# A change to a kernel

A Trainium2 kernel in Tile for eight cores. Each change is traced through the code before it is run; then its result is given, and at the end why.

## The inputs

From the reference program:

~~~python
kernel_name = 'mk_seq_preln_d1_jaxref_r8_932339'
~~~

The reference program's inputs, by name, type and shape, before any split over the cores:

~~~text
L0_attn_x: bfloat16 [2, 1024, 128]
L0_attn_W_spin: bfloat16 [128, 128]
L0_attn_b_spin: bfloat16 [128]
L0_attn_W_global: bfloat16 [128, 128]
L0_attn_W_J: bfloat16 [128, 128]
L0_attn_beta: bfloat16 [1]
L0_ffn_gate_w: bfloat16 [8, 128]
L0_ffn_w1: bfloat16 [8, 128, 256]
L0_ffn_w2: bfloat16 [8, 256, 128]
L0_ffn_w3: bfloat16 [8, 128, 256]
~~~

## The kernel

This version passes the check below.

~~~python
import math
import concourse.bass as bass
from concourse import mybir
from concourse.libnrt import PhysicalAddress, get_dma_mask_from_physical, logical_to_physical_core_id
ACT = mybir.ActivationFunctionType
ALU = mybir.AluOpType
AX = mybir.AxisListType
ET = mybir.EngineType
BF = mybir.dt.bfloat16
F32 = mybir.dt.float32
I32 = mybir.dt.int32
GROUPS = [list(range(8))]
NK, D, NQ, E, H = 1024, 128, 256, 8, 256
EPS = 1e-5
LIM = 50.0
ORDER = """
bn0 bn1 ag0 bn3 ag1 bn2 ve0 ag3 w2624:0 Tw ag2 bn5 pw0 Bmm ve1 WT bn7 Bs bn6 pw1 ag7 w384:4 Hmm nmr0 Amb ag6 n1_ n0_
Tg ve3 bn4 Hs pw3 nmr1 ag5 betaf w128:0 F0 ag4 n3_ n2_ ve2 xT0 TT pw2 nmr3 w576:1 F1 n7_ Amm n6_ GWm SG1 xT1 AT n4_ V0
GW n5_ F3 ST00 sq sk0 F2 xT3 ST10 xT2 EX00 NR MF nm V1 EX10 ST01 mf fl ST11 sk1 EX01 SG2 PV00 sg w256:3 PV01 EX11 IF
rec0 PV10 fd0 PV11 th0 rec1 rs0 fd1 b20 th1 a20 LOAD v20 rs1 p20 b21 a21 n20 v21 w3648:0 T20 p21 x2T0 w704:0 U100 n21
L0 U300 si00 mx0 T21 U101 df0 x2T1 U102 tg0 mk0 hs00 L1 U113 dn0 rc0 U110 mx1 si01 wg0 m300 df1 U112 e10 mk1 G00 tg1
e20 si02 G01 dn1 e30 U103 gm00 si12 U111 rc1 wn0 U301 wg1 gm01 si03 D00 G10 hs01 y00 G11 gm10 U302 si10 m301 U303 gs11
m302 U311 U310 si11 gm11 D02 hs11 m303 D01 U312 hs10 y01 U313 m311 m312 D03 si13 hs13 o0 D12 m310 D11 m313 D10 e11 D13
e21 e31 o1
""".split()
BANK = dict(
    item.split("=")
    for item in """
Bp=1 Tp=0 Hp=2 Gp=4 tp0=5 tp1=6 tp2=4 tp3=2 Ap=3 ST00=5 ST01=1 ST10=6 ST11=4 nrm=3 V0=1 V1=2 gw=7 mfp=7 sgp=0 zp0=5
xp0=7 lp0=2 gb00=2 gb01=1 h100=6 h300=1 yq0=2 h101=4 h301=5 Y=4 h102=5 h302=1 h103=4 h303=5 zp1=3 xp1=0 lp1=3 gb10=0
gb11=4 h110=6 h310=0 h111=3 h311=6 h112=0 h312=1 h113=7 h313=3
""".split()
)
ON = dict(
    item.split("=")
    for item in """
gm11=ACT m300=POOL m301=POOL m310=ACT m311=POOL m313=ACT mf=DVE n0=ACT n3=ACT n6=ACT raw00=1 sg=ACT sk1=DVE xT0=DVE
xT1=DVE xT2=DVE xT3=DVE
""".split()
)
FREE_BANKS = "0123"
def input_shard_spec():
    return {"L0_attn_x": ("core_a", None, None)}
def kernel(tc, ins, outs):
    nc = tc.nc
    PE, DVE, SC, PL, SP = nc.tensor, nc.vector, nc.scalar, nc.gpsimd, nc.sync
    ENG = {"DVE": DVE, "ACT": SC, "POOL": PL}
    x = ins["L0_attn_x"][0]
    out = outs[0]
    with (
        tc.tile_pool(name="sb", bufs=1) as cp,
        tc.tile_pool(name="ps", bufs=1, space=bass.MemoryType.PSUM) as pp,
    ):
        def sb(name, shape, dt=F32):
            return cp.tile(shape, dt, name=name)
        xr = x.rearrange("(c p t) d -> c p t d", c=4, p=128)
        xo = x.rearrange("(c t p) d -> c p t d", c=4, p=128)
        xb = sb("xb", [128, 8, D], BF)
        for arm in tc.SwitchCoreId([ET.SP], n=128):
            own = arm.logical % 4
            for c in range(4):
                SP.dma_start(out=xb[:, 2 * c : 2 * c + 2, :], in_=(xr if c else xo)[(own + c) % 4])
        W = sb("W", [128, D], BF)
        Wg = sb("Wg", [128, D], BF)
        WJ = sb("WJ", [128, D], BF)
        bcol = sb("bcol", [128, 1], BF)
        beta = sb("beta", [128, 1], BF)
        gw = sb("gw", [8, D], BF)
        w1 = sb("w1", [128, E, H], BF)
        w3 = sb("w3", [128, E, H], BF)
        w2 = sb("w2", [128, E, 2, D], BF)
        SP.dma_start(out=bcol[:], in_=ins["L0_attn_b_spin"].rearrange("(p o) -> p o", o=1))
        SP.dma_start(out=Wg[:], in_=ins["L0_attn_W_global"][:, :])
        SP.dma_start(out=gw[:], in_=ins["L0_ffn_gate_w"][:, :])
        SP.dma_start(out=beta[:], in_=ins["L0_attn_beta"].rearrange("(o p) -> o p", o=1).to_broadcast([128, 1]))
        SP.dma_start(out=w1[:], in_=ins["L0_ffn_w1"].rearrange("e d h -> d e h"))
        SP.dma_start(out=w3[:], in_=ins["L0_ffn_w3"].rearrange("e d h -> d e h"))
        SP.dma_start(out=w2[:], in_=ins["L0_ffn_w2"].rearrange("e (p c) d -> p e c d", c=2))
        ones = sb("ones", [128, 512], BF)
        ident = sb("ident", [128, 128], BF)
        nident = sb("nident", [128, 128], BF)
        ident2 = sb("ident2", [128, 128], BF)
        scratch = sb("scratch", [128, 1])
        epst = sb("epst", [128, 1])
        nhalf = sb("nhalf", [128, 2])
        ybuf = nc.dram_tensor("ybuf", [8, 2, 128, D], BF)
        osb = sb("osb", [128, 2, D], BF)
        st, mv, ve, rstd, nmr = sb("st", [128, 8, 6]), sb("mv", [128, 8, 2]), sb("ve", [128, 8]), sb("rstd", [128, 8]), sb("nmr", [128, 8])
        xn = sb("xn", [128, 8, D], BF)
        xnT = sb("xnT", [128, NK], BF)
        sk = sb("sk", [128, 8, D + 1], BF)
        AT = sb("AT", [128, NQ], BF)
        sq = sb("sq", [128, NQ], BF)
        nmax = sb("nmax", [128, 1])
        flag = sb("flag", [128, 1], I32)
        Bs, Hs, WT = sb("Bs", [128, D], BF), sb("Hs", [128, D], BF), sb("WT", [128, D], BF)
        TT = sb("TT", [128, D + 8], BF)
        WgT, gwT = TT[:, 0:D], TT[:, D : D + 8]
        GW = sb("GW", [128, D], BF)
        betaf = sb("betaf", [128, 1])
        mx, mxb = sb("mx", [128, 2, 2]), sb("mxb", [128, 2], BF)
        PT = sb("PT", [128, 2, 8, 128], BF)
        mf = sb("mf", [128, 1], BF)
        sg = sb("sg", [128, 2, D])
        h, th, fld = sb("h", [128, 2, D]), sb("th", [128, 2, D]), sb("fld", [128, 2, D])
        rden = sb("rden", [128, 2])
        st2, mv2, ve2, rs2 = sb("st2", [128, 2, 6]), sb("mv2", [128, 2, 2]), sb("ve2", [128, 2]), sb("rs2", [128, 2])
        x2 = sb("x2", [128, 2, D], BF)
        x2T = sb("x2T", [128, 2, 128], BF)
        sl = sb("sl", [128, 2, 4, 4, 128], BF)
        hh = sb("hh", [128, 2, 4, 4, 128], BF)
        h3s = sb("h3s", [128, 2, 4, 4, 128], BF)
        top, df, tg, dn, ee, mk = (sb(n, [128, 2, 8]) for n in ("top", "df", "tg", "dn", "ee", "mk"))
        es = sb("es", [128, 2])
        wgt = sb("wgt", [128, 2, 8], BF)
        wgn = sb("wgn", [128, 2, 8])
        xg = sb("xg", [128, 2, E, 128], BF)
        gs = sb("gs", [128, 2, E, 128], BF)
        acc = sb("acc", [128, 2, D])
        live = {}
        def ps(name, shape=(128, 512), dt=F32):
            if name not in live:
                live[name] = pp.tile(list(shape), dt, tag=f"bank{BANK[name]}", name=name)
            return live[name]
        def evac(name, dst, src, scale=1.0):
            if ON.get(name, "ACT") == "ACT":
                SC.activation(out=dst, in_=src, func=ACT.Copy, scale=scale)
            elif scale == 1.0:
                DVE.tensor_copy(out=dst, in_=src)
            else:
                DVE.tensor_scalar(out=dst, in0=src, scalar1=scale, scalar2=None, op0=ALU.mult)
        stages = {}
        def stage(name):
            def put(fn):
                stages[name] = fn
                return fn
            return put
        def filler(cols, bank):
            wt = pp.tile([128, 512], F32, tag=f"bank{bank}", name="warm")
            while cols > 0:
                PE.matmul(wt[:, 0 : min(512, cols)], lhsT=ones[:, 0:128], rhs=ones[:, 0 : min(512, cols)], start=True, stop=True)
                cols -= 512
        def q4(ap):
            return ap.rearrange("p (f q) -> p f q", f=4)
        @stage("Bmm")
        def _():
            PE.matmul(ps("Bp")[:, 0:D], lhsT=WJ[:], rhs=W[:], start=True, stop=True)
        @stage("Bs")
        def _():
            evac("Bs", Bs[:], ps("Bp")[:, 0:D])
        @stage("Tw")
        def _():
            PE.transpose(ps("Tp", [128, D], BF)[:], W[:], ident[:])
        @stage("WT")
        def _():
            evac("WT", WT[:], ps("Tp")[:])
        @stage("Hmm")
        def _():
            PE.matmul(ps("Hp", [128, D])[:], lhsT=W[:], rhs=Bs[:], start=True, stop=True)
        @stage("Hs")
        def _():
            evac("Hs", Hs[:], ps("Hp")[:])
        @stage("Tg")
        def _():
            gp = ps("Gp", [128, D + 8], BF)
            PE.transpose(gp[:, 0:D], Wg[:], ident[:])
            PE.transpose(gp[:, D : D + 8], gw[:], ident[0:8, 0:8])
        @stage("TT")
        def _():
            evac("TT", TT[:], ps("Gp")[:])
        @stage("GWm")
        def _():
            PE.matmul(ps("gw", [128, D])[:], lhsT=W[:], rhs=WgT, start=True, stop=True)
        @stage("GW")
        def _():
            evac("GW", GW[:], ps("gw")[:])
        @stage("betaf")
        def _():
            SC.activation(out=betaf[:], in_=beta[:], func=ACT.Copy)
        def ln1(t):
            @stage(f"bn{t}")
            def _():
                DVE.bn_stats(out=st[:, t, :], in_=xb[:, t, :])
            @stage(f"ag{t}")
            def _():
                DVE.bn_aggr(out=mv[:, t, :], in_=st[:, t, :])
            @stage(f"n{t}_")
            def _():
                on = ON.get(f"n{t}", "DVE")
                if on == "ACT":
                    SC.activation(
                        out=xn[:, t, :], in_=xb[:, t, :], func=ACT.Identity, scale=rstd[:, t : t + 1],
                        bias=nmr[:, t : t + 1],
                    )
                else:
                    ENG[on].tensor_scalar(
                        out=xn[:, t, :], in0=xb[:, t, :], scalar1=mv[:, t, 0:1], scalar2=rstd[:, t : t + 1],
                        op0=ALU.subtract, op1=ALU.mult,
                    )
        def ln1_pair(c):
            s2 = slice(2 * c, 2 * c + 2)
            @stage(f"ve{c}")
            def _():
                DVE.tensor_scalar(out=ve[:, s2], in0=mv[:, s2, 1], scalar1=EPS, scalar2=None, op0=ALU.add)
            @stage(f"pw{c}")
            def _():
                PL.tensor_tensor(out=rstd[:, s2], in0=ve[:, s2], in1=nhalf[:], op=ALU.pow)
            @stage(f"nmr{c}")
            def _():
                DVE.scalar_tensor_tensor(
                    out=nmr[:, s2], in0=mv[:, s2, 0], scalar=-1.0, in1=rstd[:, s2], op0=ALU.mult, op1=ALU.mult
                )
            @stage(f"F{c}")
            def _():
                tp = ps(f"tp{c}", [128, 2 * D], BF)
                for i in range(2):
                    PE.transpose(tp[:, i * D : (i + 1) * D], xn[:, 2 * c + i, :], ident[:])
            @stage(f"xT{c}")
            def _():
                evac(f"xT{c}", xnT[:, c * 256 : (c + 1) * 256], ps(f"tp{c}")[:])
        for t in range(8):
            ln1(t)
        for c in range(4):
            ln1_pair(c)
        @stage("Amb")
        def _():
            PE.matmul(ps("Ap", [128, NQ])[:], lhsT=Bs[:], rhs=bcol[:].to_broadcast([128, NQ]), start=True, stop=False)
        @stage("Amm")
        def _():
            PE.matmul(ps("Ap")[:], lhsT=Hs[:], rhs=xnT[:, 0:NQ], start=False, stop=True)
        @stage("AT")
        def _():
            evac("AT", AT[:], ps("Ap")[:], scale=1.0 / math.sqrt(D))
        @stage("sq")
        def _():
            ENG[ON.get("sq", "DVE")].tensor_tensor(out=sq[:], in0=AT[:], in1=AT[:], op=ALU.mult)
        @stage("NR")
        def _():
            PE.matmul(ps("nrm", [128, NQ])[:], lhsT=ones[:, 0:128], rhs=sq[:], start=True, stop=True)
        @stage("nm")
        def _():
            DVE.tensor_reduce(out=nmax[:], in_=ps("nrm")[:], axis=AX.X, op=ALU.max)
        @stage("fl")
        def _():
            DVE.tensor_scalar(out=flag[:], in0=nmax[:], scalar1=LIM * LIM / D, scalar2=None, op0=ALU.is_gt)
        def scoresT(bank, t, b, stop):
            for i in range(4):
                kt = 4 * b + i
                PE.matmul(
                    bank[:, i * 128 : (i + 1) * 128], lhsT=xnT[:, kt * 128 : (kt + 1) * 128],
                    rhs=AT[:, t * 128 : (t + 1) * 128], start=(i == 0), stop=(stop and i == 3), skip_group_check=True,
                )
        def expo(bank, t, b):
            SC.activation(out=PT[:, t, 4 * b : 4 * b + 4, :], in_=q4(bank[:]), func=ACT.Exp)
        def pv(zp, t, b):
            for kt in range(4 * b, 4 * b + 4):
                PE.matmul(zp[:], lhsT=PT[:, t, kt, :], rhs=sk[:, kt, :], start=(kt == 0), stop=(kt == 7))
        def attention(t):
            for b in range(2):
                stages[f"ST{t}{b}"] = lambda t=t, b=b: scoresT(ps(f"ST{t}{b}"), t, b, True)
                stages[f"EX{t}{b}"] = lambda t=t, b=b: expo(ps(f"ST{t}{b}"), t, b)
                stages[f"PV{t}{b}"] = lambda t=t, b=b: pv(ps(f"zp{t}", [128, D + 1]), t, b)
            @stage(f"rec{t}")
            def _():
                DVE.reciprocal(out=rden[:, t : t + 1], in_=ps(f"zp{t}")[:, D : D + 1])
            @stage(f"fd{t}")
            def _():
                DVE.scalar_tensor_tensor(
                    out=fld[:, t, :], in0=ps(f"zp{t}")[:, 0:D], scalar=rden[:, t : t + 1], in1=sg[:, t, :],
                    op0=ALU.mult, op1=ALU.add,
                )
            @stage(f"th{t}")
            def _():
                SC.activation(out=th[:, t, :], in_=fld[:, t, :], func=ACT.Tanh, scale=betaf[:])
            @stage(f"rs{t}")
            def _():
                DVE.tensor_tensor(out=h[:, t, :], in0=th[:, t, :], in1=xb[:, t, :], op=ALU.add)
            @stage(f"b2{t}")
            def _():
                DVE.bn_stats(out=st2[:, t, :], in_=h[:, t, :])
            @stage(f"a2{t}")
            def _():
                DVE.bn_aggr(out=mv2[:, t, :], in_=st2[:, t, :])
            @stage(f"v2{t}")
            def _():
                DVE.tensor_scalar(out=ve2[:, t : t + 1], in0=mv2[:, t, 1:2], scalar1=EPS, scalar2=None, op0=ALU.add)
            @stage(f"p2{t}")
            def _():
                PL.tensor_tensor(out=rs2[:, t : t + 1], in0=ve2[:, t : t + 1], in1=nhalf[:, 0:1], op=ALU.pow)
            @stage(f"n2{t}")
            def _():
                DVE.tensor_scalar(
                    out=x2[:, t, :], in0=h[:, t, :], scalar1=mv2[:, t, 0:1], scalar2=rs2[:, t : t + 1],
                    op0=ALU.subtract, op1=ALU.mult,
                )
            @stage(f"T2{t}")
            def _():
                PE.transpose(ps(f"xp{t}", [128, 128], BF)[:], x2[:, t, :], ident[:])
            @stage(f"x2T{t}")
            def _():
                if ON.get(f"x2T{t}", "DVE") == "DVE":
                    DVE.tensor_copy(out=x2T[:, t, :], in_=ps(f"xp{t}")[:])
                else:
                    SC.activation(out=x2T[:, t, :], in_=ps(f"xp{t}")[:], func=ACT.Copy)
        for t in range(2):
            attention(t)
        def values(g):
            @stage(f"V{g}")
            def _():
                vp = ps(f"V{g}", [128, 4, D])
                for i in range(4):
                    kt = 4 * g + i
                    PE.matmul(vp[:, i, :], lhsT=xnT[:, kt * 128 : (kt + 1) * 128], rhs=WT[:], start=True, stop=True)
            stages[f"sk{g}"] = lambda: evac(f"sk{g}", sk[:, 4 * g : 4 * g + 4, 0:D], ps(f"V{g}")[:])
        for g in range(2):
            values(g)
        @stage("MF")
        def _():
            mp = ps("mfp", [128, 1])
            for kt in range(8):
                PE.matmul(mp[:], lhsT=xn[:, kt, :], rhs=ones[:, 0:1], start=(kt == 0), stop=(kt == 7))
        @stage("mf")
        def _():
            evac("mf", mf[:], ps("mfp")[:], scale=1.0 / NK)
        @stage("SG1")
        def _():
            sp = ps("sgp", [128, 2, D])
            for t in range(2):
                PE.matmul(
                    sp[:, t, :], lhsT=xnT[:, t * 128 : (t + 1) * 128], rhs=WT[:], start=(t == 0), stop=False,
                    skip_group_check=True,
                )
                for rhs in (WgT, ident2[:]):
                    PE.matmul(
                        sp[:, t, :], lhsT=bcol[:].to_broadcast([128, 128]), rhs=rhs, start=False, stop=False,
                        skip_group_check=True,
                    )
        @stage("SG2")
        def _():
            sp = ps("sgp")
            for t in range(2):
                PE.matmul(
                    sp[:, t, :], lhsT=mf[:].to_broadcast([128, 128]), rhs=GW[:], start=False, stop=True,
                    skip_group_check=True,
                )
        @stage("sg")
        def _():
            if ON.get("sg", "DVE") == "DVE":
                DVE.tensor_copy(out=sg[:], in_=ps("sgp")[:])
            else:
                SC.activation(out=sg[:], in_=ps("sgp")[:], func=ACT.Copy)
        @stage("LOAD")
        def _():
            SC.activation(out=scratch[:], in_=epst[:], func=ACT.Silu)
        def safe_softmax():
            for t in range(2):
                banks = [pp.tile([128, 512], F32, tag=f"bank{FREE_BANKS[i]}", name="Ss") for i in range(2)]
                for hf in range(2):
                    PE.matmul(
                        banks[hf][:], lhsT=AT[:, t * 128 : (t + 1) * 128], rhs=xnT[:, hf * 512 : (hf + 1) * 512],
                        start=True, stop=True,
                    )
                    DVE.tensor_reduce(out=mx[:, t, hf : hf + 1], in_=banks[hf][:], axis=AX.X, op=ALU.max)
                DVE.tensor_tensor(out=mxb[:, t : t + 1], in0=mx[:, t, 0:1], in1=mx[:, t, 1:2], op=ALU.max)
                for b in range(2):
                    bank = pp.tile([128, 512], F32, tag=f"bank{FREE_BANKS[b]}", name="STs")
                    scoresT(bank, t, b, False)
                    PE.matmul(
                        q4(bank[:]), lhsT=mxb[:, t : t + 1].to_broadcast([128, 128]),
                        rhs=nident[:].unsqueeze(1).to_broadcast([128, 4, 128]), start=False, stop=True,
                        skip_group_check=True,
                    )
                    expo(bank, t, b)
            for b in range(2):
                pv(ps("zp0"), 0, b)
        def router(t):
            @stage(f"L{t}")
            def _():
                PE.matmul(ps(f"lp{t}", [128, 8])[:], lhsT=x2T[:, t, :], rhs=gwT, start=True, stop=True)
            @stage(f"mx{t}")
            def _():
                DVE.max(out=top[:, t, :], in_=ps(f"lp{t}")[:])
            @stage(f"df{t}")
            def _():
                DVE.tensor_scalar(
                    out=df[:, t, :], in0=ps(f"lp{t}")[:], scalar1=top[:, t, 0:1], scalar2=None, op0=ALU.subtract
                )
            @stage(f"mk{t}")
            def _():
                DVE.tensor_scalar(
                    out=mk[:, t, :], in0=ps(f"lp{t}")[:], scalar1=top[:, t, 1:2], scalar2=2.0, op0=ALU.is_ge, op1=ALU.mult
                )
            @stage(f"tg{t}")
            def _():
                SC.activation(out=tg[:, t, :], in_=df[:, t, :], func=ACT.Tanh, scale=0.5)
            @stage(f"dn{t}")
            def _():
                DVE.tensor_scalar(
                    out=dn[:, t, :], in0=tg[:, t, :], scalar1=-1.0, scalar2=1.0, op0=ALU.mult, op1=ALU.add
                )
            @stage(f"rc{t}")
            def _():
                DVE.reciprocal(out=dn[:, t, :], in_=dn[:, t, :])
            @stage(f"wg{t}")
            def _():
                DVE.scalar_tensor_tensor(
                    out=wgt[:, t, :], in0=dn[:, t, :], scalar=0.5, in1=mk[:, t, :], op0=ALU.subtract, op1=ALU.mult
                )
            @stage(f"e1{t}")
            def _():
                DVE.tensor_scalar(
                    out=ee[:, t, :], in0=dn[:, t, :], scalar1=2.0, scalar2=-1.0, op0=ALU.mult, op1=ALU.add
                )
            @stage(f"e2{t}")
            def _():
                DVE.tensor_reduce(out=es[:, t : t + 1], in_=ee[:, t, :], axis=AX.X, op=ALU.add)
            @stage(f"e3{t}")
            def _():
                DVE.reciprocal(out=es[:, t : t + 1], in_=es[:, t : t + 1])
            @stage(f"wn{t}")
            def _():
                DVE.tensor_scalar(out=wgn[:, t, :], in0=wgt[:, t, :], scalar1=es[:, t : t + 1], scalar2=None, op0=ALU.mult)
        raw = [[p for p in range(4) if ON.get(f"raw{t}{p}") == "1"] for t in range(2)]
        first = {}
        def gates(t, g):
            es4 = [e for p in (2 * g, 2 * g + 1) if p not in raw[t] for e in (2 * p, 2 * p + 1)]
            if not es4:
                return
            n = len(es4)
            sl4 = slice(es4[0], es4[0] + n)
            on = ON.get(f"gm{t}{g}", "DVE")
            @stage(f"G{t}{g}")
            def _():
                gb = ps(f"gb{t}{g}", [128, 4, 128])
                for i, e in enumerate(es4):
                    PE.matmul(
                        gb[:, i, :], lhsT=wgt[:, t, e : e + 1].to_broadcast([128, 128]), rhs=ident[:], start=True, stop=True
                    )
            @stage(f"gs{t}{g}")
            def _():
                SC.activation(out=gs[:, t, sl4, :], in_=ps(f"gb{t}{g}")[:, 0:n, :], func=ACT.Copy)
            @stage(f"gm{t}{g}")
            def _():
                (PL if on == "POOL" else DVE).tensor_tensor(
                    out=xg[:, t, sl4, :], in0=ps(f"gb{t}{g}")[:, 0:n, :] if on == "DVE" else gs[:, t, sl4, :],
                    in1=x2T[:, t, :].unsqueeze(1).to_broadcast([128, n, 128]), op=ALU.mult,
                )
        def mm_up(hp, w, t, p, rhs):
            for i in range(2):
                for c in range(2):
                    PE.matmul(hp[:, 2 * i + c, :], lhsT=w[:, 2 * p + i, c::2], rhs=rhs(2 * p + i), start=True, stop=True)
        def pair(t, p):
            on = ON.get(f"m3{t}{p}", "DVE")
            @stage(f"U1{t}{p}")
            def _():
                mm_up(ps(f"h1{t}{p}", [128, 4, 128]), w1, t, p, lambda e: x2T[:, t, :])
            @stage(f"si{t}{p}")
            def _():
                SC.activation(out=sl[:, t, p], in_=ps(f"h1{t}{p}")[:], func=ACT.Silu)
            @stage(f"U3{t}{p}")
            def _():
                mm_up(
                    ps(f"h3{t}{p}", [128, 4, 128]), w3, t, p,
                    (lambda e: x2T[:, t, :]) if p in raw[t] else (lambda e: xg[:, t, e, :]),
                )
            @stage(f"hs{t}{p}")
            def _():
                SC.activation(out=h3s[:, t, p], in_=ps(f"h3{t}{p}")[:], func=ACT.Copy)
            @stage(f"m3{t}{p}")
            def _():
                (PL if on == "POOL" else DVE).tensor_tensor(
                    out=hh[:, t, p], in0=ps(f"h3{t}{p}")[:] if on == "DVE" else h3s[:, t, p], in1=sl[:, t, p], op=ALU.mult
                )
            @stage(f"D{t}{p}")
            def _():
                for i in range(2):
                    for c in range(2):
                        e = 2 * p + i
                        if p in raw[t]:
                            y = ps(f"yq{t}", [128, 4, D])[:, 2 * raw[t].index(p) + i, :]
                            key, start = f"yq{t}", f"yq{t}" not in first
                        else:
                            y = ps("Y", [128, 2, D])[:, t, :]
                            key, start = "Y", "Y" not in first
                        first[key] = True
                        PE.matmul(
                            y, lhsT=hh[:, t, p, 2 * i + c, :], rhs=w2[:, e, c, :], start=start, stop=(c == 1),
                            skip_group_check=True,
                        )
        def gated_sum(t):
            todo = [e for p in raw[t] for e in (2 * p, 2 * p + 1)]
            for i, e in enumerate(todo):
                @stage(f"y{t}{e}")
                def _(i=i, e=e):
                    DVE.scalar_tensor_tensor(
                        out=acc[:, t, :], in0=ps(f"yq{t}")[:, i, :], scalar=wgn[:, t, e : e + 1],
                        in1=acc[:, t, :] if i else h[:, t, :], op0=ALU.mult, op1=ALU.add,
                    )
            @stage(f"o{t}")
            def _():
                DVE.scalar_tensor_tensor(
                    out=osb[:, t, :], in0=ps("Y")[:, t, :], scalar=es[:, t : t + 1],
                    in1=acc[:, t, :] if todo else h[:, t, :], op0=ALU.mult, op1=ALU.add,
                )
        for t in range(2):
            router(t)
            for g in range(2):
                gates(t, g)
            for p in range(4):
                pair(t, p)
            gated_sum(t)
        with tc.manual_schedule(engines={ET.PE, ET.DVE, ET.Activation, ET.Pool}):
            PL.dma_start(out=W[:], in_=ins["L0_attn_W_spin"][:, :])
            PL.dma_start(out=WJ[:], in_=ins["L0_attn_W_J"][:, :])
            DVE.memset(ones[:], 1.0)
            DVE.memset(epst[:], 0.0)
            PL.affine_select(
                out=ident[:], in_=ones[:, 0:128], pattern=[[-1, 128]], compare_op=ALU.is_equal,
                fill=0.0, base=0, channel_multiplier=1,
            )
            SC.activation(out=scratch[:], in_=epst[:], func=ACT.Exp)
            DVE.memset(nhalf[:], -0.5)
            DVE.memset(sk[:, :, D : D + 1], 1.0)
            DVE.tensor_scalar(out=nident[:], in0=ident[:], scalar1=-1.0, scalar2=None, op0=ALU.mult)
            DVE.tensor_scalar(out=ident2[:], in0=ident[:], scalar1=2.0, scalar2=None, op0=ALU.mult)
            for name in ORDER:
                if name == "IF":
                    unsafe = nc.values_load(
                        flag[0:1, 0:1], engines=[ET.PE, ET.DVE, ET.Activation], min_val=0, max_val=1,
                        skip_runtime_bounds_check_because="a comparison gives 0 or 1",
                    )
                    with tc.If(unsafe > 0):
                        safe_softmax()
                elif name[0] == "w" and ":" in name:
                    cols, bank = name[1:].split(":")
                    filler(int(cols), bank)
                else:
                    stages[name]()
        with tc.collective(replica_groups=GROUPS, shared_outs=[ybuf[:, :, :, :]], sems=2) as cc:
            for arm in tc.SwitchCoreId([ET.Pool], n=128):
                rank = arm.logical % 8
                if rank == 0:
                    total = 0
                    for r in range(1, 8):
                        src = logical_to_physical_core_id(arm.logical + r, arm.node_id_4)
                        total += bin(get_dma_mask_from_physical(src, arm.pa.phys)).count("1")
                    cc.wait_entry_barrier(synchronizes=[ybuf[:, :, :, :]])
                    for t in range(2):
                        cc.wait_inc(cc.sems[t], total, acquire=[ybuf[:, t, :, :]])
                else:
                    dst = logical_to_physical_core_id(arm.logical - rank, arm.node_id_4)
                    pa = PhysicalAddress.from_phys(dst, node_id=arm.node_id_4)
                    for t in range(2):
                        cc.remote_dma(
                            ybuf[rank, t, :, :], osb[:, t, :], remote_sem=cc.sems[t], pid=pa.pnc,
                            routing_id=pa.rid, dma_engine_mask=get_dma_mask_from_physical(arm.pa.phys, dst),
                        )
        orow = out.rearrange("b n d -> (b n) d").rearrange("(r t p) d -> r t p d", r=8, p=128)
        for arm in tc.SwitchCoreId([ET.SP], n=128):
            if arm.logical % 8 == 0:
                SP.dma_start(out=orow[0].rearrange("t p d -> p t d"), in_=osb[:])
                for t in range(2):
                    SP.dma_start(out=orow[1:8, t], in_=ybuf[1:8, t, :, :])
~~~

## The check

Each version is built for the chip and then run in the instruction-level simulator with its race detector on. The run must end, and the outputs must be finite and agree with the reference within bounds. A version can fail by a data race, a semaphore race, a deadlock, NaN or inf, wrong values, a read of memory that it has not written, or a refusal by the build. The simulator fills memory that was never written with NaN and refuses most reads of bytes that still belong to an earlier tile. Tile gives a tile its slot at its first write; tiles of one tag take their slots in the order in which the code first writes them, while other ready work may be reordered; a deadlock over slots is found when the kernel is built. The race detector takes semaphore waits and drains, with what follows from them, as order. Queue order serves between TensorE's matmuls and transposes, except in the row-tile case below; on another engine it does not order a compute instruction's write after an earlier compute instruction's read, whatever the distance. It also counts as data races, when nothing orders them, two engines on one PSUM bank and 32-partition quadrant, reads included; two matmuls from different row tiles of one tiling mode into one bank and quadrant; and two Pool instructions in which different Q7 cores both read or both write the same 16 partitions, the cores being counted from each operand's start partition. A wait on an engine's compute instruction covers its earlier compute instructions. Most reads of SBUF or PSUM bytes last written under another tensor's name are refused, padding included.

## Change 1, to the kernel above

~~~diff
--- before.py
+++ after.py
@@ -59,7 +59,7 @@
         for arm in tc.SwitchCoreId([ET.SP], n=128):
             own = arm.logical % 4
             for c in range(4):
-                SP.dma_start(out=xb[:, 2 * c : 2 * c + 2, :], in_=(xr if c else xo)[(own + c) % 4])
+                SP.dma_start(out=xb[:, 2 * c : 2 * c + 2, :], in_=xr[(own + c) % 4])
         W = sb("W", [128, D], BF)
         Wg = sb("Wg", [128, D], BF)
         WJ = sb("WJ", [128, D], BF)
@@ -73,6 +73,9 @@
         SP.dma_start(out=Wg[:], in_=ins["L0_attn_W_global"][:, :])
         SP.dma_start(out=gw[:], in_=ins["L0_ffn_gate_w"][:, :])
         SP.dma_start(out=beta[:], in_=ins["L0_attn_beta"].rearrange("(o p) -> o p", o=1).to_broadcast([128, 1]))
+        xq = sb("xq", [128, 2, D], BF)
+        for arm in tc.SwitchCoreId([ET.SP], n=128):
+            SP.dma_start(out=xq[:], in_=xo[arm.logical % 4])
         SP.dma_start(out=w1[:], in_=ins["L0_ffn_w1"].rearrange("e d h -> d e h"))
         SP.dma_start(out=w3[:], in_=ins["L0_ffn_w3"].rearrange("e d h -> d e h"))
         SP.dma_start(out=w2[:], in_=ins["L0_ffn_w2"].rearrange("e (p c) d -> p e c d", c=2))
@@ -81,6 +84,7 @@
         nident = sb("nident", [128, 128], BF)
         ident2 = sb("ident2", [128, 128], BF)
         scratch = sb("scratch", [128, 1])
+        opened = sb("opened", [128, 1])
         epst = sb("epst", [128, 1])
         nhalf = sb("nhalf", [128, 2])
         ybuf = nc.dram_tensor("ybuf", [8, 2, 128, D], BF)
@@ -88,6 +92,8 @@
         st, mv, ve, rstd, nmr = sb("st", [128, 8, 6]), sb("mv", [128, 8, 2]), sb("ve", [128, 8]), sb("rstd", [128, 8]), sb("nmr", [128, 8])
         xn = sb("xn", [128, 8, D], BF)
         xnT = sb("xnT", [128, NK], BF)
+        xnq = xnT[:, 0:NQ].rearrange("d (t p) -> d p t", t=2)
+        xqT = sb("xqT", [128, 2, 128], BF)
         sk = sb("sk", [128, 8, D + 1], BF)
         AT = sb("AT", [128, NQ], BF)
         sq = sb("sq", [128, NQ], BF)
@@ -227,10 +233,11 @@
             PE.matmul(ps("Ap", [128, NQ])[:], lhsT=Bs[:], rhs=bcol[:].to_broadcast([128, NQ]), start=True, stop=False)
         @stage("Amm")
         def _():
-            PE.matmul(ps("Ap")[:], lhsT=Hs[:], rhs=xnT[:, 0:NQ], start=False, stop=True)
+            PE.matmul(ps("Ap")[:], lhsT=Hs[:], rhs=xnq, start=False, stop=True)
         @stage("AT")
         def _():
             evac("AT", AT[:], ps("Ap")[:], scale=1.0 / math.sqrt(D))
+            PL.tensor_copy(out=xqT[:], in_=xnT[:, 0:NQ].rearrange("d (p t) -> d t p", t=2))
         @stage("sq")
         def _():
             ENG[ON.get("sq", "DVE")].tensor_tensor(out=sq[:], in0=AT[:], in1=AT[:], op=ALU.mult)
@@ -274,7 +281,7 @@
                 SC.activation(out=th[:, t, :], in_=fld[:, t, :], func=ACT.Tanh, scale=betaf[:])
             @stage(f"rs{t}")
             def _():
-                DVE.tensor_tensor(out=h[:, t, :], in0=th[:, t, :], in1=xb[:, t, :], op=ALU.add)
+                DVE.tensor_tensor(out=h[:, t, :], in0=th[:, t, :], in1=xq[:, t, :], op=ALU.add)
             @stage(f"b2{t}")
             def _():
                 DVE.bn_stats(out=st2[:, t, :], in_=h[:, t, :])
@@ -327,7 +334,7 @@
             sp = ps("sgp", [128, 2, D])
             for t in range(2):
                 PE.matmul(
-                    sp[:, t, :], lhsT=xnT[:, t * 128 : (t + 1) * 128], rhs=WT[:], start=(t == 0), stop=False,
+                    sp[:, t, :], lhsT=xqT[:, t, :], rhs=WT[:], start=(t == 0), stop=False,
                     skip_group_check=True,
                 )
                 for rhs in (WgT, ident2[:]):
@@ -521,6 +528,7 @@
             SC.activation(out=scratch[:], in_=epst[:], func=ACT.Exp)
             DVE.memset(nhalf[:], -0.5)
             DVE.memset(sk[:, :, D : D + 1], 1.0)
+            DVE.memset(opened[:], 0.0)
             DVE.tensor_scalar(out=nident[:], in0=ident[:], scalar1=-1.0, scalar2=None, op0=ALU.mult)
             DVE.tensor_scalar(out=ident2[:], in0=ident[:], scalar1=2.0, scalar2=None, op0=ALU.mult)
             for name in ORDER:
@@ -536,7 +544,7 @@
                     filler(int(cols), bank)
                 else:
                     stages[name]()
-        with tc.collective(replica_groups=GROUPS, shared_outs=[ybuf[:, :, :, :]], sems=2) as cc:
+        with tc.collective(replica_groups=GROUPS, shared_outs=[ybuf[:, :, :, :], opened[:]], sems=2) as cc:
             for arm in tc.SwitchCoreId([ET.Pool], n=128):
                 rank = arm.logical % 8
                 if rank == 0:
~~~

### Trace

1. Hunks, in the diff's order.
   - The `xb` load uses `xr` for c=0 too, so slots 0 and 1 change row order.
   - New tile `xq` [128, 2, D] BF, loaded on SP from `xo[arm.logical % 4]`.
   - New tile `opened` [128, 1] F32.
   - New view `xnq` over `xnT[:, 0:NQ]`, and new tile `xqT` [128, 2, 128] BF.
   - Stage `Amm` takes `rhs=xnq`; its bank is `Ap`, bank 3.
   - Stage `AT` gains a `PL.tensor_copy` into `xqT`.
   - Stage `rs{t}` reads `xq` in place of `xb`.
   - Stage `SG1` reads `xqT[:, t, :]` as `lhsT`; its bank is `sgp`, bank 0.
   - `DVE.memset(opened[:], 0.0)` is added, and `opened[:]` joins `shared_outs`.
   - `ORDER`, `BANK` and `ON` are not in the diff.

2. The `xb` load. `xr` is `"(c p t) d -> c p t d"` with p=128, and 1024 rows over c=4 and p=128 give t=2. Slot t, partition p of the own chunk now holds chunk row 2p+t. Before the change, `xo` gave row 128t+p. `F0` transposes `xn[:, 0, :]` into columns 0 to 127 of `tp0` and `xn[:, 1, :]` into 128 to 255, and `xT0` copies them. Column 128t+p of `xnT` therefore holds row 2p+t: column 0 is row 0, column 1 is row 2, column 127 is row 254, column 128 is row 1, column 255 is row 255.

3. Do keys and values stay consistent? `scoresT` and `values` both take `xnT[:, kt * 128 : (kt + 1) * 128]`, so `PT` and `sk` carry the same key permutation for each kt. The sum over keys does not depend on the order. `MF` sums all rows. These uses close.

4. The `xq` load and the residual. `xo` is `"(c t p) d -> c p t d"`, so `xq[p, t]` is row 128t+p. It is a full write of a named tile, on the SP queue, traced before `rs{t}`. The output view `"(r t p) d -> r t p d"` is natural too, so `h` needs natural rows and `xq` gives them.

5. `xnq` in `Amm`. The view `"d (t p) -> d p t"` with t=2 reads column 128t+p at position 2p+t. Position 0 is row 0, position 1 is column 128 and so row 1, position 2 is column 1 and so row 2, position 255 is row 255. `AT` is therefore in natural query order. The moving operand has 128·2 = 256 columns and the output has 256 fp32 columns, 1 KiB of one bank, within the limit the Trainium skill's PSUM page gives. The operand has one more free dimension than the output; the counts agree, and the printed code does not show whether the builder wants equal ranks. Its bytes come from `xT0`, traced before `Amm`.

6. The copy in `AT`. Source `xnT` and destination `xqT` are both SBUF, so the Pool engine may run it; the skill bars Pool only from PSUM. Both operands start at partition 0, so each Q7 core stays on its own 16 partitions. The shapes are [128, 2, 128] on both sides. `xnT[:, 0:NQ]` was written by `xT0` on DVE, earlier in `ORDER`, so the source is ready under a tracked dependency.

7. Does that copy give natural rows? The view `"d (p t) -> d t p"` with t=2 puts column 2p+t at `xqT[:, t, p]`. For t=0, p=0 it is column 0, row 0. For t=0, p=1 it is column 2, row 4, where `sg[:, 0, :]` needs row 1 on partition 1. For t=0, p=64 it is column 128, row 1, where row 64 is needed. For t=1, p=127 it is column 255, row 255. The permutation is the inverse of the one wanted, and it does not equal it. So even with the copy in time, `sg` would hold the `SG1` term of other rows, and `fd{t}` would add it to natural-order attention. That is a wrong-values fault.

8. When is `xqT` written, and when read? The only writer is in stage `AT`. The only reader is `SG1`: `lhsT=xqT[:, t, :]`. `ORDER` has the run `F1 n7_ Amm n6_ GWm SG1 xT1 AT n4_ V0`. The loop `for name in ORDER:` calls `stages[name]()` in that sequence, inside `tc.manual_schedule` with PE and Pool among its engines. `SG1` is therefore traced before `AT`, with `xT1` between them. In the old kernel `SG1` read `xnT`, which `xT0` had filled earlier, so the position was harmless.

9. Could tracking turn the order round? The dependency is built from access history in the traced order. At `SG1` no write to `xqT` exists, so no wait on the Pool copy can attach to the matmul. The later Pool copy instead becomes a write after that read, and waits for `SG1`. A further route is closed too: the copy follows `evac("AT", ...)` in tracing, and no stage earlier than `SG1` touches `xqT`. So both trips, t=0 reading `xqT[:, 0, :]` and t=1 reading `xqT[:, 1, :]`, read bytes that nobody has written, 128 columns each on 128 partitions. The tile has not even had its first write, at which it gets its slot. This holds on every schedule.

10. The remaining places. `opened` is memset on DVE before the collective is traced, and no printed instruction reads it. `wait_entry_barrier` still names only `ybuf`, and the `wait_inc` counts and `total` are untouched. How the builder treats an SBUF tile in `shared_outs` that nobody writes remotely is not in the printed lines. The space growth is 512 B for `xq`, 512 B for `xqT` and a padded `opened` per partition, which is small.

11. Weighing. Two faults stand. The wrong permutation in `xqT` would give finite wrong values, but it sits behind the earlier one: `SG1` loads `xqT` as its stationary operand before any instruction has written it. With unwritten memory refused, that read should be met first. NaN through `sg`, or a refusal by the build for the tile without a slot, are lesser variants of the same cause. The forecast is a read of memory never written.

Verdict before the run: it reads memory that it has not written, or goes out of bounds (chance of passing: 2 in 100).

### Result

The version read memory that it had not written, or went out of bounds.

~~~text
concourse.bass_interp.WorkerFailure: Worker process crashed during simulation: 1 (exit code 1), 2 (exit code 1), 3 (exit code 1), 4 (exit code 1), 5 (exit code 1), 6 (exit code 1), 7 (exit code 1), 8 (exit code 1)
Worker 1 raised RuntimeError: Attempt to read data for sbuf tensor xqT_776 (id: 33) accessed memory that's uninitialized
(The other workers' errors are in this exception's `raised`, and on stderr.)
~~~

## Trying a fix

Steps 8 and 9 found this: `xqT_776`, id 33, is the `xqT` that `SG1` loads before stage `AT` writes it, on all eight workers. The copy belongs between `xT0` and `SG1`, so in `Amm`, with step 7's inverted permutation mended through `xnq`.

~~~diff
--- before.py
+++ after.py
@@ -94,5 +94,5 @@
         xnT = sb("xnT", [128, NK], BF)
         xnq = xnT[:, 0:NQ].rearrange("d (t p) -> d p t", t=2)
-        xqT = sb("xqT", [128, 2, 128], BF)
+        xqT = sb("xqT", [128, NQ], BF)
         sk = sb("sk", [128, 8, D + 1], BF)
         AT = sb("AT", [128, NQ], BF)
@@ -235,8 +235,8 @@
         def _():
             PE.matmul(ps("Ap")[:], lhsT=Hs[:], rhs=xnq, start=False, stop=True)
+            PL.tensor_copy(out=xqT[:].rearrange("d (p t) -> d p t", t=2), in_=xnq)
         @stage("AT")
         def _():
             evac("AT", AT[:], ps("Ap")[:], scale=1.0 / math.sqrt(D))
-            PL.tensor_copy(out=xqT[:], in_=xnT[:, 0:NQ].rearrange("d (p t) -> d t p", t=2))
         @stage("sq")
         def _():
@@ -335,5 +335,5 @@
             for t in range(2):
                 PE.matmul(
-                    sp[:, t, :], lhsT=xqT[:, t, :], rhs=WT[:], start=(t == 0), stop=False,
+                    sp[:, t, :], lhsT=xqT[:, t * 128 : (t + 1) * 128], rhs=WT[:], start=(t == 0), stop=False,
                     skip_group_check=True,
                 )
~~~

`xT0`, `Amm`, `SG1` is the order in `ORDER`, so the copy has its source and the matmul gets a tracked wait. Column 128t+p of `xnT`, row 2p+t, lands in column 2p+t of `xqT`, all 256 written. The Pool waits only on earlier DVE work, so no cycle arises, and space is unchanged. The remaining risk is a fault the early stop hid, such as `opened` in `shared_outs` or the shape of `xnq`; passing is more likely. Chance of passing: 86 in 100.

The patched version passed the check.

The run confirms that the read and the values now hold; the patched version was not run on a chip. The patch cures the fault and keeps the whole change; `SG1` now waits for a Pool copy that it needs. Stage `SG1`, before its matmuls, would also do. No run tested the permutation hunk alone. The cause says "on all eight workers", but only Worker 1's error is printed; for the others only exit codes are.

## Why change 1 failed

Dependencies come from the access history in traced order, so a read that is traced before the only write of its tile gets no wait on that write. The rule comes from the order of the code and the check's refusal of unwritten bytes. Before the change `SG1` read `xnT`, which `xT0` had already filled.

A chip would be harmed too (not run): the matmul would use whatever stood in SBUF, with nothing ordering the later copy before it.

The trace in hindsight. The forecast was right. Step 8 decided it, by setting the only writer against the only reader in `ORDER`; step 9 showed that tracking cannot reverse them.

Step 7's second fault holds by arithmetic. No run shows its wrong values; the patched version lacks it, since its copy puts row n at column n.

Two open doubts are settled by the patched version, in which both lines stay and pass: `xnq` as a moving operand with an extra dimension in `Amm` (step 5), and `opened` in `shared_outs` (step 10). Step 11's variants, a build refusal or NaN, did not occur.

To carry over. When a reader is switched to a new buffer in a kernel whose stages are called from an ordered list, find the new writer's stage in that list and check that it comes before the reader's; then run the index map of the copy with a few real positions.
